# A change to a kernel

A Trainium2 kernel in raw Bass. Each change is traced through the code before it is run; then its result is given, and at the end why.

## The inputs

From the reference program:

~~~python
kernel_name = 'mk_lm_tower_d1_tok_ids4096_r4_ae824a'
~~~

The reference program's inputs, by name, type and shape:

~~~text
x: int32 [4, 1024]
mask_BS_i1_0: int32 [4, 1024]
mask_BS_i0_1: int32 [4, 1024]
L0_tok_weight: float32 [8000, 1024]
L0_tok_lora_A_cl: float32 [8000, 128]
L0_tok_lora_B_cl: float32 [128, 1024]
L0_tok_lora_A_lm: float32 [8000, 128]
L0_tok_lora_B_lm: float32 [128, 1024]
L0_tok_lora_A_cl_prime: float32 [8000, 128]
L0_tok_lora_B_cl_prime: float32 [128, 1024]
L0_attn_Wq: float32 [1024, 1024]
L0_attn_Wk: float32 [256, 1024]
L0_attn_Wv: float32 [256, 1024]
L0_attn_Wo: float32 [1024, 1024]
L0_ffn_up: float32 [16, 64, 256]
L0_ffn_down: float32 [16, 256, 64]
L0_ffn_perm: int32 [1024]
~~~

## The kernel

This version passes the check below. Parts that the changes do not touch are left out, as marked.

~~~python
import concourse.bass as bass
from concourse import mybir
from contextlib import ExitStack
F32 = mybir.dt.float32
F32R = mybir.dt.float32r
I32 = mybir.dt.int32
ALU = mybir.AluOpType
ACT = mybir.ActivationFunctionType
AX_X = mybir.AxisListType.X
P = 128
B, S, D = 4, 1024, 1024
V, R = 8000, 128
NH, NKV = 32, 8
HD = D // NH
GQ = NH // NKV
T = S // P
KT = D // P
H = S // 2
FH, FD, FM = 16, 64, 256
MT = 2 + NKV
SCALE = float(HD) ** -0.5
EPS = 1e-5
NEG = -3.0e38
C_B, C_V, C_M, C_O, C_U, NCHUNK = 0, 4, 6, 16, 24, 28
# ... lines 25 to 27 left out
PIECES = [(qt, kh, j) for qt in range(T) for kh in range(qt // 4 + 1) for j in range(GQ)]
NPIECE = len(PIECES)
FIRST = 4 * GQ
USES = [("P", k) for k in range(FIRST + 2)] + [("T", 0)] + [("P", k) for k in range(FIRST + 2, NPIECE)] + [("T", 1)]
# ... lines 32 to 37 stand in the diff
    q0 = max(H * qh, P * kt)
    return q0, H * (qh + 1) - q0
def uses_of(n):
    first = sum(SPREAD[:n])
    return list(range(first, first + SPREAD[n]))
def piece_width(k):
    qt, kh, _ = PIECES[k]
# ... lines 45 to 47 left out
def program(nc, ids, mask1, mask0, table_w, table_a1, table_a23, chunks, down, cos, sin, perm_up, perm_down, out):
    with ExitStack() as ctx:
        def sb(name, shape, dt=F32):
            return ctx.enter_context(nc.sbuf_tensor(name, shape, dt))
        def sem(name):
            return ctx.enter_context(nc.semaphore(name))
        qk_dram = nc.dram_tensor("qk_dram", (2, MT * P, S), F32, kind="Internal").ap()
        y_dram = nc.dram_tensor("y_dram", (2 * D, S), F32, kind="Internal").ap()
        z_dram = nc.dram_tensor("z_dram", (D, S), F32, kind="Internal").ap()
        m_dram = nc.dram_tensor("m_dram", (2, 2, 2, FIRST, P), F32, kind="Internal").ap()
        h = sb("h", [P, T, D])
        x_hi = sb("x_hi", [P, KT, S], F32R)
        x_lo = sb("x_lo", [P, KT, S], F32R)
        ring = sb("ring", [P, 8, 1024], F32R)
        kst = sb("kst", [P, 2, S], F32R)
        work = sb("work", [P, 3, GQ, H])
        v_all = sb("v_all", [P, T, NKV * HD])
        vg = sb("vg", [P, 2, T, HD])
# ... lines 66 to 76 stand in the diff
        stats = sb("stats", [P, T, 2, 6])
        mv = sb("mv", [P, T, 2])
        ve = sb("ve", [P, T])
        sd = sb("sd", [P, T])
        rstd = sb("rstd", [P, T])
        nwt = sb("nwt", [P, T])
        mx = sb("mx", [P, 2, GQ, T, 3])
        negm = sb("negm", [P, 2, 2, FIRST])
        m_hi = sb("m_hi", [FIRST, 2, P], F32R)
# ... lines 86 to 118 stand in the diff
        raw_in = [sem(f"raw_in{u}") for u in range(2)]
# ... lines 120 to 126 stand in the diff
        emb_ps = sem("emb_ps")
        h_set = sem("h_set")
        st_set = sem("st_set")
        mv_set = sem("mv_set")
        ln_ve = sem("ln_ve")
        ln_sd = sem("ln_sd")
        ln_nw = sem("ln_nw")
        y_set = sem("y_set")
        y_ps = sem("y_ps")
        y_hi = sem("y_hi")
        y_lo = sem("y_lo")
        v_ps = sem("v_ps")
        v_set = sem("v_set")
# ... lines 140 to 164 left out
        o_lo = sem("o_lo")
        op_ps = sem("op_ps")
# ... lines 167 to 179 stand in the diff
        f_set = sem("f_set")
        stored = sem("stored")
# ... lines 182 to 187 left out
        @block.sync
        def _(sp):
# ... lines 190 to 197 stand in the diff
                sp.dma_start(raw[:, u, :], chunks[bass.ds(c, 1), :, :].rearrange("o p n -> (o p) n")).then_inc(raw_in[u], 16)
            def load_group(b, g, u, x):
                cols = slice(H * x, H * x + H)
                for row, half in ((0, 0), (1, 1), (2, 0)):
                    sp.dma_start(f32(ring[HD * row:HD * row + HD, 4 * u:4 * u + GQ, cols]),
                                 qk_dram[half, bass.ds((2 + g) * P, P), cols].rearrange("(j d) n -> d j n", d=HD)).then_inc(qk_in[u][x], 16)
# ... lines 204 to 206 left out
            def max_rows(gi, u, x):
                gate(mx_rd, gi * NUSE + USES.index(("T", x)) + 3)
                sp.dma_start(m_dram[0, u, x, :, :], f32(m_hi[:, x, :])).then_inc(m_st, 16)
                sp.dma_start(m_dram[1, u, x, :, :], f32(m_lo[:, x, :])).then_inc(m_st, 16)
                gate(m_st, (gi * 2 + x + 1) * 32)
# ... lines 212 to 221 stand in the diff
                        gate(p_lo, (b * MT + m) * 2 + hf + 3)
                        for x, src in ((0, r_hi), (1, r_lo)):
                            sp.dma_start(qk_dram[x, bass.ds(m * P, P), H * hf:H * hf + H], f32(src[:, hf, :])).then_inc(p_out[hf], 16)
# ... lines 225 to 232 left out
                for m in range(6, MT):
# ... lines 234 to 236 left out
                    if m == 8:
                        max_rows(b * NKV, 0, 0)
                for hf in range(2):
                    gate(p_out[hf], (b + 1) * (MT * 32) + 32)
                for x in range(2):
                    load_group(b, 1, 1, x)
                max_rows(b * NKV, 0, 1)
                def group(g, u, ahead=True):
                    gi = b * NKV + g
                    max_rows(gi + 1, 1 - u, 0)
                    if ahead:
                        gate(st_ps, gi * NSTEP + 8)
                        load_group(b, g + 2, u, 0)
                        gate(st_ps, gi * NSTEP + NSTEP)
                        load_group(b, g + 2, u, 1)
                    max_rows(gi + 1, 1 - u, 1)
                with sp.Fori(0, 3) as gg:
# ... lines 254 to 263 stand in the diff
                with sp.Fori(0, T) as t:
                    gate(y_lo, (b * 2 + 1) * T + t + 3)
# ... lines 266 to 271 stand in the diff
                for x in range(4):
                    cols = slice(2 * P * x, 2 * P * x + 2 * P)
                    sp.dma_start(z_sb[:, :, cols], z_dram[:, cols].rearrange("(k p) n -> p k n", p=P)).then_inc(z_in[x], 16)
                with sp.Fori(0, T) as t:
# ... lines 276 to 282 stand in the diff
            pool.sem_inc(p_lo, 2)
            pool.sem_inc(o_lo, 2)
            pool.memset(ident[:], 0.0).then_inc(consts, 1)
# ... lines 286 to 292 left out
            pool.wait_ge(idx_ok, 1)
            def gate(s, value):
                pool.wait_ge(s, value)
                pool.sem_inc(gate_pool, 1)
# ... lines 297 to 317 stand in the diff
                def rotated_lo(m, hf):
                    gate(p_hi, (b * MT + m) * 2 + hf + 1)
                    pool.tensor_tensor(r_lo[:, hf, :], r_cos[:, hf, :], f32(r_hi[:, hf, :]), ALU.subtract).then_inc(p_lo, 1)
# ... lines 321 to 330 left out
                def group(g, u, first=False, last=False):
                    gi = b * NKV + g
                    for n in range(NSTEP):
                        if n in DIAG:
                            gate(e_set, gi * NSTEP + n + 2)
                            pool.affine_select(out=work[:, n % 3, :, 0:P], in_=work[:, n % 3, :, 0:P], compare_op=ALU.is_ge,
                                               fill=0.0, base=0, pattern=[[0, GQ], [1, P]], channel_multiplier=-1).then_inc(e_mask, 1)
                        if n == 2 and not first:
                            split_attn(g - 1, 1)
                        if n == 3 and not last:
                            if not first:
                                gate(o_ps, gi * 2)
# ... lines 343 to 348 stand in the diff
                    col = x_lo[:, bass.ds(g, 1), H * qh:H * qh + H].rearrange("p o n -> p (o n)")
                    src = x_hi[:, bass.ds(g, 1), H * qh:H * qh + H].rearrange("p o n -> p (o n)")
                    pool.tensor_tensor(col, attn[:, qh, :], f32(src), ALU.subtract).then_inc(o_lo, 1)
                gate(v_set, (b + 1) * T + 4)
                values(0, 0)
                group(0, 0, first=True)
                with pool.Fori(0, 3) as gg:
                    group(gg * 2 + 1, 1)
# ... lines 357 to 384 stand in the diff
            act.sem_inc(e_set, 1)
            act.sem_inc(gel_set, 2)
            def gate(s, value):
                act.wait_ge(s, value)
                act.sem_inc(gate_act, 1)
# ... lines 390 to 418 stand in the diff
                    act.activation(r_hi[:, hf, :], r_cos[:, hf, :], ACT.Copy).then_inc(p_hi, 1)
                with act.Fori(0, MT // 2 - 1) as mm:
                    for u in range(2):
                        rotated_hi(mm * 2 + u, 0)
                        gate(p_ps, (b * MT + mm * 2 + u + 1) * 2)
                        split_hi(b, mm + 4, 2 + u, u)
                        rotated_hi(mm * 2 + u, 1)
# ... lines 426 to 432 stand in the diff
                        act.wait_ge(st_ps, gi * NSTEP + n + 1)
                        act.activation(work[:, n % 3, :, 0:w], ps[:, 0:GQ, 0:w], ACT.Exp, scale=SCALE).then_inc(e_set, 1)
                        if n == 1 and not first:
# ... lines 436 to 441 stand in the diff
                                   attn[:, qh, :], ACT.Copy).then_inc(o_hi, 1)
                group(0, first=True)
# ... lines 444 to 465 stand in the diff
            dve.sem_inc(h_set, 2)
            dve.sem_inc(y_lo, 2)
            dve.sem_inc(p_out[0], 32)
            dve.sem_inc(p_out[1], 32)
            dve.sem_inc(mx_rd, 2)
# ... lines 471 to 474 left out
            def gate(s, value):
                dve.wait_ge(s, value)
                dve.sem_inc(gate_dve, 1)
            chain = [0]
            def link(ins):
# ... lines 480 to 548 stand in the diff
                    gate(p_ps, r + 1)
                    bank = ps[:, 2 * u + hf, :]
                    v.tensor_tensor(r_sin[:, hf, :], bank, sin_sb[:, H * hf:H * hf + H], ALU.mult).then_inc(p_sin, 1)
                    v.tensor_tensor(r_cos[:, hf, :], bank, cos_sb[:, H * hf:H * hf + H], ALU.mult).then_inc(p_cos, 1)
# ... lines 553 to 602 left out
                def group(g, u, first=False, last=False):
                    for n in range(NSTEP):
                        todo = [] if last else uses_of(n)
                        for k in todo[:2]:
                            maximum(g + 1, 1 - u, k)
                        if n == 1 and not first:
                            normalise_attn(g - 1, 1)
                        if n == 3 + LAG:
                            normalise_attn(g, 0)
                        for k in todo[2:]:
                            maximum(g + 1, 1 - u, k)
                group(0, 0, first=True)
                with dve.Fori(0, 3) as gg:
                    group(gg * 2 + 1, 1)
# ... lines 617 to 634 stand in the diff
                        gate(z_out[u], (b * (FH // 4) + pp // 2) * 16)
                    gate(dn_ps, b * (FH // 2) + pp + 1)
                    v.tensor_copy(d_out[:, u, :], ps[:, 4 + 2 * u:6 + 2 * u, :].rearrange("p a n -> p (a n)")).then_inc(dn_set, 1)
                with dve.Fori(0, T // 2) as tt:
                    for u in range(2):
# ... lines 640 to 646 stand in the diff
            def gate(s, value):
                pe.wait_ge(s, value)
                pe.sem_inc(gate_pe, 1)
# ... lines 650 to 704 stand in the diff
                    terms = [(l, rr) for k in range(KT) for l, rr in halves(
                        hi(2 + u)[:, P * k:P * k + P], lo(2 + u)[:, P * k:P * k + P],
                        x_hi[:, k, H * hf:H * hf + H], x_lo[:, k, H * hf:H * hf + H])]
                    for k, (l, rr) in enumerate(terms):
                        last = mm_(ps[:, 2 * u + hf, :], l, rr, start=k == 0, stop=k == len(terms) - 1)
# ... lines 710 to 775 left out
                def group(g, u, own, half, first=False, last=False):
                    for n in range(NSTEP):
                        todo = shares([] if last else uses_of(n), 4)
                        def maxima(k):
                            for x in todo[k]:
                                maximum(g + 1, 1 - u, x, half)
                        maxima(0)
                        scores(g, u, n, own)
                        before = (g, u, n - LAG) if n >= LAG else (g - 1, 1 - u, NSTEP + n - LAG)
                        maxima(1)
                        if n >= LAG or not first:
                            weighted(*before, False)
                            maxima(2)
                            weighted(*before, True)
                        else:
                            maxima(2)
                        maxima(3)
# ... lines 793 to 796 left out
                group(7, 1, 3, 4, last=True)
                for n in range(NSTEP - LAG, NSTEP):
# ... lines 799 to 832 stand in the diff
                    for hf in range(2):
                        for m in range(2):
                            for e in range(2):
                                w0 = ((2 * pp + e) * 2 + m) * FD
                                last = mm_(ps[FD * e:FD * e + FD, 4 + 2 * (pp % 2) + hf, :], down_sb[:, w0:w0 + FD],
# ... lines 838 to 862 left out
    wv = a["L0_attn_Wv"].T.reshape(2, 4, P, 256).transpose(0, 2, 1, 3).reshape(2, P, 1024)
# ... lines 864 to 870 left out
    inv = (np.float32(1.0) / np.float32(10000.0) ** (np.arange(0, HD, 2, dtype=np.float32) / np.float32(HD))).astype(np.float32)
    ang = np.outer(np.arange(S, dtype=np.float32), inv).astype(np.float32)
    cos = np.tile(np.repeat(np.cos(ang).T, 2, 0), (4, 1)).astype(np.float32)
    sin = (np.tile(np.repeat(np.sin(ang).T, 2, 0), (4, 1)) * np.tile(np.array([[1.0], [-1.0]]), (64, 1))).astype(np.float32)
    perm = a["L0_ffn_perm"].astype(np.int32) if a["L0_ffn_perm"].dtype != np.int32 else a["L0_ffn_perm"]
    perm_up = np.tile(perm.reshape(FH, FD), (1, 2)).T
    perm_down = perm.reshape(FH // 2, P).T
# ... lines 878 to 893 left out
~~~

## The check

Each version is built for the chip and then run in the instruction-level simulator with its race detector on. The run must end, and the outputs must be finite and agree with the reference within bounds. A version can fail by a data race, a semaphore race, a deadlock, NaN or inf, wrong values, a read of memory that it has not written, or a refusal by the build. The simulator fills memory that was never written with NaN and refuses most reads of bytes that still belong to an earlier tile. The race detector takes semaphore waits and drains, with what follows from them, as order. Queue order serves between TensorE's matmuls and transposes, except in the row-tile case below; on another engine it does not order a compute instruction's write after an earlier compute instruction's read, whatever the distance. It also counts as data races, when nothing orders them, two engines on one PSUM bank and 32-partition quadrant, reads included; two matmuls from different row tiles of one tiling mode into one bank and quadrant; and two Pool instructions in which different Q7 cores both read or both write the same 16 partitions, the cores being counted from each operand's start partition. A wait on an engine's compute instruction covers its earlier compute instructions. Most reads of SBUF or PSUM bytes last written under another tensor's name are refused, padding included.

## Change 1, to the kernel above

~~~diff
--- before.py
+++ after.py
@@ -32,6 +32,8 @@
 NUSE = len(USES)
 SPREAD = [6, 4, 3, 2, 5, 5, 5, 5, 5, 4, 3, 3]
 START = [[], []] + [list(range(NUSE * n // 6, NUSE * (n + 1) // 6)) for n in range(6)]
+V_BANKS = [0, 1, 4, 5]
+V_TURNS = {0: T - 2, 3: T - 1}
 LAG = 2
 def step_range(n):
     qh, kt = STEPS[n]
@@ -66,11 +68,11 @@
         raw = sb("raw", [P, 2, 1024])
         cos_sb = sb("cos_sb", [P, S])
         sin_sb = sb("sin_sb", [P, S])
-        a_rows = sb("a_rows", [P, 2, 3 * R])
         attn = sb("attn", [P, 2, H])
+        r_hi = sb("r_hi", [P, 2, H], F32R)
         rden = sb("rden", [P, H // HD, HD])
+        a_own = sb("a_own", [P, 2, 3 * R], F32R)
         rcol = sb("rcol", [P, H // HD, 1])
-        r_hi = sb("r_hi", [P, 2, H], F32R)
         ident = sb("ident", [P, P])
         causal = sb("causal", [P, P])
         ones = sb("ones", [P, HD])
@@ -86,33 +88,43 @@
         m_lo = sb("m_lo", [FIRST, 2, P], F32R)
         idx_raw = sb("idx_raw", [P, 3, B * T], I32)
         idx_neg = sb("idx_neg", [P, 3, B * T], I32)
-        idx_all = sb("idx_all", [P, B * T, 3], I32)
-        idx_now = sb("idx_now", [P, 2, 3], I32)
+        idx_all = sb("idx_all", [P, 3, B * T + T // 2], I32)
+        w_now = sb("w_now", [P, T], I32)
+        a_now = sb("a_now", [P, 2, 2, T // 2], I32)
         pu = sb("pu", [P, FH], I32)
-        pu_now = sb("pu_now", [P, 2, 1], I32)
         pd = sb("pd", [P, FH // 2], I32)
-        pd_now = sb("pd_now", [P, 2, 1], I32)
         ps = ctx.enter_context(nc.psum_tensor("ps", [P, 8, 512], F32))
         r_lo = attn[:].bitcast(F32R)
+        attn_flat = attn[:].rearrange("p u n -> p (u n)")
+        a_rows = [attn_flat[:, 0:3 * R], attn_flat[:, 3 * R:6 * R], rden[:].rearrange("p c i -> p (c i)")[:, 0:3 * R],
+                  vg[:].rearrange("p u t n -> p (u t n)")[:, 0:3 * R]]
+        a_t = [a_own[:], r_hi[:].rearrange("p u n -> p (u n)")[:, 0:6 * R].rearrange("p (x n) -> p x n", x=2)]
         flat = work[:].rearrange("p a j n -> p (a j n)")
-        w_rows = flat[:, 0:2048].rearrange("p (u n) -> p u n", u=2)
         y = flat[:, 2048:4096].rearrange("p (u n) -> p u n", u=2)
         r_cos = flat[:, 0:1024].rearrange("p (u n) -> p u n", u=2)
         r_sin = flat[:, 1024:2048].rearrange("p (u n) -> p u n", u=2)
         r_swap = flat[:, 2048:3072].rearrange("p (u n) -> p u n", u=2)
         gel = flat[:, 0:4096].rearrange("p (a m n) -> p a m n", a=4, m=2)
         d_out = flat[:, 4096:6144].rearrange("p (u n) -> p u n", u=2)
-        kflat = kst[:].rearrange("p u n -> p (u n)")
-        a_t = kflat[:, 0:1536].rearrange("p (u x n) -> p u x n", u=2, x=2)
+        b_w = ring[:, 0:6, :].rearrange("p a n -> p (a n)").rearrange("p (c x n) -> p c x n", c=4, x=2)
         down_sb = v_all[:].rearrange("p t n -> p (t n)")
         z_sb = x_hi[:].bitcast(F32)
         def hi(s):
             return ring[:, 2 * s, :]
         def lo(s):
             return ring[:, 2 * s + 1, :]
+        def slot(c):
+            if c < C_V:
+                return b_w[:, c, 0, :], b_w[:, c, 1, :], 768
+            if c == C_V + 1:
+                return kst[:, 0, :], kst[:, 1, :], 1024
+            s = {C_V: 3, C_M: 2, C_M + 1: 3}[c]
+            return hi(s), lo(s), 1024
         def f32(ap):
             return ap.bitcast(F32)
         loaded = sem("loaded")
+        tables_in = sem("tables_in")
+        pu_set = sem("pu_set")
         consts = sem("consts")
         idx_ok = sem("idx_ok")
         prep = sem("prep")
@@ -120,7 +132,8 @@
         w_hi = sem("w_hi")
         w_lo = sem("w_lo")
         idx_cp = sem("idx_cp")
-        gathered = [sem(f"gathered{u}") for u in range(2)]
+        w_in = [sem(f"w_in{u}") for u in range(4)]
+        a_in = [sem(f"a_in{u}") for u in range(4)]
         at_ps = sem("at_ps")
         at_hi = sem("at_hi")
         at_lo = sem("at_lo")
@@ -167,13 +180,11 @@
         op_set = sem("op_set")
         y_out = sem("y_out")
         down_in = sem("down_in")
-        pu_cp = sem("pu_cp")
-        t_in = [sem(f"t_in{u}") for u in range(2)]
+        t_in = [sem(f"t_in{u}") for u in range(4)]
         up_ps = sem("up_ps")
         gel_set = sem("gel_set")
         dn_ps = sem("dn_ps")
         dn_set = sem("dn_set")
-        pd_cp = sem("pd_cp")
         z_out = [sem(f"z_out{u}") for u in range(2)]
         z_in = [sem(f"z_in{x}") for x in range(4)]
         f_ps = sem("f_ps")
@@ -190,8 +201,8 @@
             def gate(s, value):
                 sp.wait_ge(s, value)
                 sp.sem_inc(gate_sp, 1)
-            for dst, src in ((idx_raw[:, 0, :], ids), (idx_raw[:, 1, :], mask1), (idx_raw[:, 2, :], mask0),
-                             (cos_sb[:], cos), (sin_sb[:], sin), (pu[:], perm_up), (pd[:], perm_down)):
+            sp.sem_inc(stored, 16 * T)
+            for dst, src in ((idx_raw[:, 0, :], ids), (idx_raw[:, 1, :], mask1), (idx_raw[:, 2, :], mask0)):
                 sp.dma_start(dst, src).then_inc(loaded, 16)
             def load_chunk(b, c, u):
                 gate(w_lo, b * NCHUNK + c + 1)
@@ -212,10 +223,13 @@
                 for half in range(2):
                     sp.dma_start(f32(ring[96 + half:97 + half, 4 * u:4 * u + GQ, H * x:H * x + H]),
                                  m_dram[half, u, x, :, :].rearrange("(o j t) n -> o j (t n)", o=1, j=GQ)).then_inc(m_in[x], 16)
+            for c in range(C_M):
+                load_chunk(0, c, c % 2)
+                if c == 1:
+                    for dst, src in ((cos_sb[:], cos), (sin_sb[:], sin), (pu[:], perm_up), (pd[:], perm_down)):
+                        sp.dma_start(dst, src).then_inc(tables_in, 16)
             with sp.Fori(0, B) as b:
-                for c in range(6):
-                    load_chunk(b, c, c % 2)
-                for c in range(6, 10):
+                for c in range(C_M, 10):
                     load_chunk(b, c, c % 2)
                 def store(m):
                     for hf in range(2):
@@ -254,10 +268,10 @@
                     for u in range(2):
                         group(gg * 2 + u, u)
                 group(6, 0, ahead=False)
+                for c in range(18, 20):
+                    load_chunk(b, c, c % 2)
                 gate(o_ps, (b + 1) * (2 * NKV))
                 sp.dma_start(down_sb, down).then_inc(down_in, 16)
-                for c in range(18, 20):
-                    load_chunk(b, c, c % 2)
                 with sp.Fori(0, 4) as n:
                     for u in range(2):
                         load_chunk(b, n * 2 + u + 20, u)
@@ -266,6 +280,8 @@
                     for x, src in enumerate((x_hi, x_lo)):
                         sp.dma_start(y_dram[D * x:D * x + D, bass.ds(t * P, P)].rearrange("(k p) n -> p k n", p=P),
                                      f32(src[:, :, bass.ds(t * P, P)])).then_inc(y_out, 16)
+                for c in range(C_M):
+                    load_chunk(b + 1, c, c % 2)
                 gate(y_out, (b + 1) * (32 * T))
                 for u in range(2):
                     gate(z_out[u], (b + 1) * (16 * FH // 4))
@@ -276,7 +292,7 @@
                     gate(f_set, b * T + t + 3)
                     sp.dma_start(out[bass.ds((b * T + t) * P, P), :],
                                  h[:, bass.ds(t, 1), :].rearrange("p o n -> p (o n)")).then_inc(stored, 16)
-            sp.wait_ge(stored, 16 * B * T)
+            sp.wait_ge(stored, 16 * (B + 1) * T)
         @block.gpsimd
         def _(pool):
             pool.sem_inc(w_lo, 2)
@@ -297,21 +313,35 @@
             def split_lo(b, c, s, u):
                 gate(w_hi, b * NCHUNK + c + 1)
                 pool.tensor_tensor(lo(s), raw[:, u, :], f32(hi(s)), ALU.subtract).then_inc(w_lo, 1)
+            def first_lo(b, c):
+                dst_hi, dst_lo, n = slot(c)
+                gate(w_hi, b * NCHUNK + c + 1)
+                pool.tensor_tensor(dst_lo, raw[:, c % 2, 0:n], f32(dst_hi), ALU.subtract).then_inc(w_lo, 1)
+            def lora_rows(t):
+                u = t % 4
+                for dst, table, k in ((a_rows[u][:, 0:R], table_a1, 0), (a_rows[u][:, R:3 * R], table_a23, 1)):
+                    pool.indirect_dma_start(dst, None, table, bass.IndirectOffsetOnAxis(ap=a_now[:, t // 4, k, u:u + 1], axis=0)).then_inc(a_in[u], 16)
+            pool.tensor_copy(a_now[:, 0, :, :], idx_all[:, 1:3, 0:T // 2]).then_inc(idx_cp, 1)
+            pool.wait_ge(idx_cp, 1)
+            for t in range(4):
+                lora_rows(t)
+            for c in range(C_M):
+                first_lo(0, c)
             with pool.Fori(0, B) as b:
-                for c in range(4):
-                    split_lo(b, C_B + c, c, c % 2)
-                with pool.Fori(0, T // 2) as tt:
-                    for u in range(2):
-                        n = b * T + tt * 2 + u
-                        gate(h_set, n + 1)
-                        pool.tensor_copy(idx_now[:, u, :], idx_all[:, bass.ds(n, 1), :].rearrange("p o i -> p (o i)")).then_inc(idx_cp, 1)
-                        gate(idx_cp, n + 1)
-                        for k, (dst, table, rows) in enumerate(((w_rows[:, u, :], table_w, V), (a_rows[:, u, 0:R], table_a1, V),
-                                                               (a_rows[:, u, R:3 * R], table_a23, V))):
-                            pool.indirect_dma_start(dst, None, table, bass.IndirectOffsetOnAxis(ap=idx_now[:, u, k:k + 1], axis=0)).then_inc(gathered[u], 16)
-                for c, s in ((4, 0), (5, 1), (6, 2), (7, 3)):
-                    split_lo(b, c, s, c % 2)
-                gate(emb_ps, (b + 1) * T)
+                pool.tensor_copy(w_now[:], idx_all[:, 0, bass.ds(b * T, T)]).then_inc(idx_cp, 1)
+                pool.tensor_copy(a_now[:, 1, :, :], idx_all[:, 1:3, bass.ds(b * T + T // 2, T // 2)]).then_inc(idx_cp, 1)
+                gate(idx_cp, b * 3 + 3)
+                gate(stored, (b + 1) * (16 * T))
+                for t in range(T):
+                    if t >= 4:
+                        gate(h_set, b * T + t - 4 + 3)
+                    pool.indirect_dma_start(h[:, t, :], None, table_w, bass.IndirectOffsetOnAxis(ap=w_now[:, t:t + 1], axis=0)).then_inc(w_in[t % 4], 16)
+                    if t < 4:
+                        gate(at_ps, b * T + t + 1)
+                        lora_rows(t + 4)
+                for c in (C_M, C_M + 1):
+                    first_lo(b, c)
+                gate(v_ps, (b + 1) * T)
                 gate(w_lo, b * NCHUNK + 8 + 2)
                 pool.memset(f32(kst[96:98, :, :]), 1.0).then_inc(k_ones, 1)
                 gate(k_ones, b + 1)
@@ -343,6 +373,9 @@
                             values(g + 1, 1 - u)
                         if n == 8:
                             split_attn(g, 0)
+                        if last and n in (5, 6):
+                            c = C_O + n - 5
+                            split_lo(b, c, n - 5, c % 2)
                 def split_attn(g, qh):
                     k = (b * NKV + g) * 2 + qh
                     gate(o_hi, k + 1)
@@ -357,28 +390,35 @@
                     group(gg * 2 + 2, 0)
                 group(7, 1, last=True)
                 split_attn(7, 1)
-                for c in range(16, 20):
+                for c in range(18, 20):
                     split_lo(b, c, c - 16, c % 2)
                 with pool.Fori(0, 2) as nn:
                     for k in range(4):
                         split_lo(b, nn * 4 + 20 + k, k, k % 2)
                 gate(y_out, (b + 1) * (32 * T))
-                def gather(hh, u):
-                    pool.tensor_copy(pu_now[:, u, :], pu[:, bass.ds(hh, 1)]).then_inc(pu_cp, 1)
-                    gate(pu_cp, b * FH + hh + 1)
-                    pool.indirect_dma_start(f32(kst[:, u, :]), None, y_dram, bass.IndirectOffsetOnAxis(ap=pu_now[:, u, :], axis=0)).then_inc(t_in[u], 16)
-                for u in range(2):
-                    gather(u, u)
+                pool.wait_ge(pu_set, 1)
+                pool.tensor_copy(a_now[:, 0, :, :], idx_all[:, 1:3, bass.ds((b + 1) * T, T // 2)]).then_inc(idx_cp, 1)
+                gate(idx_cp, b * 3 + 4)
+                def gather(hh):
+                    pool.indirect_dma_start(f32(x_lo[:, hh % 4, :]), None, y_dram, bass.IndirectOffsetOnAxis(ap=pu[:, hh:hh + 1], axis=0)).then_inc(t_in[hh % 4], 16)
+                for hh in range(4):
+                    gather(hh)
                 for pp in range(FH // 2):
-                    for u in range(2):
-                        if pp < FH // 2 - 1:
-                            gate(up_ps, b * (2 * FH) + (2 * pp + u) * 2 + 2)
-                            gather(2 * pp + 2 + u, u)
+                    for hh in (2 * pp, 2 * pp + 1):
+                        if hh + 4 < FH:
+                            gate(up_ps, b * (2 * FH) + hh * 2 + 2)
+                            gather(hh + 4)
+                    if 2 <= pp < 6:
+                        lora_rows(pp - 2)
+                    for c in {3: (0,), 5: (1,), 6: (2,), 7: (3,)}.get(pp, ()):
+                        first_lo(b + 1, c)
                     gate(dn_set, b * (FH // 2) + pp + 3)
-                    pool.tensor_copy(pd_now[:, pp % 2, :], pd[:, pp:pp + 1]).then_inc(pd_cp, 1)
-                    gate(pd_cp, b * (FH // 2) + pp + 1)
-                    pool.indirect_dma_start(z_dram, bass.IndirectOffsetOnAxis(ap=pd_now[:, pp % 2, :], axis=0),
+                    pool.indirect_dma_start(z_dram, bass.IndirectOffsetOnAxis(ap=pd[:, pp:pp + 1], axis=0),
                                             d_out[:, pp % 2, :], None).then_inc(z_out[pp % 2], 16)
+                for c in range(C_V, C_M):
+                    first_lo(b + 1, c)
+            for u in range(4):
+                pool.wait_ge(a_in[u], (2 * B + 1) * 32)
         @block.scalar
         def _(act):
             act.sem_inc(v_set, 4)
@@ -390,29 +430,40 @@
             def split_hi(b, pair, s, u):
                 gate(raw_in[u], (b * (NCHUNK // 2) + pair + 1) * 16)
                 act.activation(hi(s), raw[:, u, :], ACT.Copy).then_inc(w_hi, 1)
-            def layernorm(b, which):
-                act.wait_ge(ln_ve, b * 2 + which + 1)
-                act.activation(sd[:], ve[:], ACT.Sqrt).then_inc(ln_sd, 1)
-                with act.Fori(0, T // 2) as tt:
-                    for u in range(2):
-                        t = tt * 2 + u
-                        gate(y_ps, (b * 2 + which) * T + t + 1)
-                        act.activation(x_hi[:, :, bass.ds(t * P, P)],
-                                       ps[:, 4 + 2 * u:6 + 2 * u, :].rearrange("p a (k n) -> p (a k) n", n=P), ACT.Copy).then_inc(y_hi, 1)
+            def first_hi(b, c):
+                dst_hi, _, n = slot(c)
+                gate(raw_in[c % 2], (b * (NCHUNK // 2) + c // 2 + 1) * 16)
+                act.activation(dst_hi, raw[:, c % 2, 0:n], ACT.Copy).then_inc(w_hi, 1)
+            def root(ln, t):
+                gate(ln_ve, ln * T + t + 1)
+                act.activation(sd[:, t:t + 1], ve[:, t:t + 1], ACT.Sqrt).then_inc(ln_sd, 1)
+            def stream_hi(ln, t, pair):
+                gate(y_ps, ln * T + t + 1)
+                act.activation(x_hi[:, :, P * t:P * t + P], ps[:, pair:pair + 2, :].rearrange("p a (k n) -> p (a k) n", n=P), ACT.Copy).then_inc(y_hi, 1)
+            for c in range(C_M):
+                first_hi(0, c)
             with act.Fori(0, B) as b:
-                for c in range(4):
-                    split_hi(b, c // 2, c, c % 2)
-                with act.Fori(0, T // 2) as tt:
-                    for u in range(2):
-                        act.wait_ge(at_ps, b * T + tt * 2 + u + 1)
-                        act.activation(a_t[:, u, 0, :], ps[:, u, 0:3 * R], ACT.Copy).then_inc(at_hi, 1)
+                def lora_hi(t):
+                    act.wait_ge(at_ps, b * T + t + 1)
+                    act.activation(a_t[t % 2][:, 0, :], ps[:, t % 2, 0:3 * R], ACT.Copy).then_inc(at_hi, 1)
+                ln = b * 2
+                lora_hi(0)
+                for t in range(T):
+                    if t < T - 1:
+                        lora_hi(t + 1)
+                    if t >= 1:
+                        root(ln, t - 1)
+                    if t >= 2:
+                        stream_hi(ln, t - 2, 6)
+                root(ln, T - 1)
                 act.wait_ge(emb_ps, (b + 1) * T)
-                for c in range(4, 8):
-                    split_hi(b, c // 2, c - 4, c % 2)
-                layernorm(b, 0)
+                first_hi(b, C_M)
                 for t in range(T):
                     act.wait_ge(v_ps, b * T + t + 1)
-                    act.activation(v_all[:, t, :], ps[:, 4 + t % 4, 0:NKV * HD], ACT.Copy).then_inc(v_set, 1)
+                    act.activation(v_all[:, t, :], ps[:, V_BANKS[t % 4], 0:NKV * HD], ACT.Copy).then_inc(v_set, 1)
+                    if t in V_TURNS:
+                        stream_hi(ln, V_TURNS[t], 6)
+                first_hi(b, C_M + 1)
                 def rotated_hi(m, hf):
                     gate(p_add, (b * MT + m) * 2 + hf + 1)
                     act.wait_ge(p_out[hf], (b * MT + m + 1) * 32)
@@ -426,7 +477,7 @@
                 for u in range(2):
                     rotated_hi(MT - 2 + u, 0)
                     rotated_hi(MT - 2 + u, 1)
-                def group(g, first=False):
+                def group(g, first=False, last=False):
                     gi = b * NKV + g
                     for n in range(NSTEP):
                         w = step_range(n)[1]
@@ -436,6 +487,8 @@
                             attn_hi(g - 1, 1)
                         if n == 7:
                             attn_hi(g, 0)
+                        if last and n in (4, 5):
+                            split_hi(b, C_O // 2, n - 4, n - 4)
                 def attn_hi(g, qh):
                     gate(o_nm, (b * NKV + g) * 2 + qh + 2)
                     act.activation(x_hi[:, bass.ds(g, 1), H * qh:H * qh + H].rearrange("p o n -> p (o n)"),
@@ -444,22 +497,36 @@
                 with act.Fori(0, 3) as gg:
                     group(gg * 2 + 1)
                     group(gg * 2 + 2)
-                group(7)
+                group(7, last=True)
                 attn_hi(7, 1)
                 gate(st_ps, (b + 1) * (NKV * NSTEP))
-                for c in range(16, 20):
+                for c in range(18, 20):
                     split_hi(b, c // 2, c - 16, c % 2)
-                with act.Fori(0, 2) as nn:
-                    for k in range(4):
-                        gate(op_ps, (b * 4 + nn * 2 + k // 2 + 1) * T)
-                        split_hi(b, nn * 2 + 10 + k // 2, k, k % 2)
-                layernorm(b, 1)
+                def next_hi(c):
+                    gate(op_ps, (b * 4 + (c - 20) // 2 + 1) * T)
+                    split_hi(b, c // 2, c % 4, c % 2)
+                for c in range(20, 26):
+                    next_hi(c)
+                ln = b * 2 + 1
+                for t in range(T + 2):
+                    if t < T:
+                        root(ln, t)
+                    else:
+                        next_hi(26 + t - T)
+                    if t >= 2:
+                        stream_hi(ln, t - 2, 4 + 2 * (t % 2))
                 for hh in range(FH):
+                    for c, done in {5: ((0, 3),), 9: ((1, 7),), 12: ((2, 11),), 13: ((3, 11),)}.get(hh, ()):
+                        gate(up_ps, b * (2 * FH) + 2 * done + 2)
+                        first_hi(b + 1, c)
                     for hf in range(2):
                         act.wait_ge(up_ps, b * (2 * FH) + 2 * hh + hf + 1)
                         if hh >= 2 and hf == 0:
                             act.wait_ge(dn_ps, b * (FH // 2) + hh // 2)
                         act.activation(gel[:, 2 * (hh % 2) + hf, :, :], ps[:, 2 * hf:2 * hf + 2, :], ACT.Gelu).then_inc(gel_set, 1)
+                gate(up_ps, (b + 1) * (2 * FH))
+                first_hi(b + 1, C_V)
+                first_hi(b + 1, C_V + 1)
         @block.vector
         def _(dve):
             v = nc.vector
@@ -480,69 +547,66 @@
                 chain[0] += 1
                 ins.then_inc(prep, 1)
                 dve.wait_ge(prep, chain[0])
-            dve.wait_ge(loaded, 7 * 16)
+            dve.wait_ge(loaded, 3 * 16)
             link(v.memset(mx[:], NEG))
             link(v.tensor_tensor(idx_raw[:, 1, :], idx_raw[:, 1, :], idx_raw[:, 0, :], ALU.mult))
             link(v.tensor_tensor(idx_raw[:, 2, :], idx_raw[:, 2, :], idx_raw[:, 0, :], ALU.mult))
             link(v.tensor_scalar(idx_neg[:], idx_raw[:], 0, V, ALU.is_lt, ALU.mult))
             link(v.tensor_tensor(idx_raw[:], idx_raw[:], idx_neg[:], ALU.add))
-            link(v.tensor_scalar(idx_all[:].rearrange("p n i -> p i n"), idx_raw[:], 0, V - 1, ALU.max, ALU.min))
-            link(v.tensor_scalar(pu[FD:P, :], pu[FD:P, :], D, None, ALU.add))
+            link(v.memset(idx_all[:, :, B * T:B * T + T // 2], 0))
+            v.tensor_scalar(idx_all[:, :, 0:B * T], idx_raw[:], 0, V - 1, ALU.max, ALU.min).then_inc(idx_ok, 1)
+            dve.wait_ge(tables_in, 4 * 16)
+            v.tensor_scalar(pu[FD:P, :], pu[FD:P, :], D, None, ALU.add).then_inc(pu_set, 1)
             dve.wait_ge(consts, 5)
-            dve.sem_inc(idx_ok, 1)
-            def tile_stats(t):
+            def tile_stats(ln, t):
+                n = ln * T + t
                 for k in range(2):
-                    v.bn_stats(out=stats[:, bass.ds(t, 1), k, :].rearrange("p o n -> p (o n)"),
-                               in_=h[:, bass.ds(t, 1), H * k:H * k + H].rearrange("p o n -> p (o n)")).then_inc(st_set, 1)
-            def layernorm(b, which):
-                ln = b * 2 + which
-                gate(st_set, (ln + 1) * (2 * T))
+                    v.bn_stats(out=stats[:, t, k, :], in_=h[:, t, H * k:H * k + H]).then_inc(st_set, 1)
+                gate(st_set, n * 2 + 2)
+                v.bn_aggr(out=mv[:, t, :], in_=stats[:, t, :, :].rearrange("p k s -> p (k s)")).then_inc(mv_set, 1)
+                gate(mv_set, n + 1)
+                v.tensor_scalar(ve[:, t:t + 1], mv[:, t, 1:2], EPS, None, ALU.add).then_inc(ln_ve, 1)
+            def normalise(ln, t):
+                n = ln * T + t
+                one, inv, nw = ve[:, t:t + 1], rstd[:, t:t + 1], nwt[:, t:t + 1]
+                gate(ln_sd, n + 1)
+                v.reciprocal(inv, sd[:, t:t + 1]).then_inc(ln_nw, 1)
+                gate(ln_nw, n * 4 + 1)
+                v.scalar_tensor_tensor(nw, inv, inv, one, ALU.mult, ALU.mult).then_inc(ln_nw, 1)
+                gate(ln_nw, n * 4 + 2)
+                v.tensor_scalar(nw, nw, -0.5, 1.5, ALU.mult, ALU.add).then_inc(ln_nw, 1)
+                gate(ln_nw, n * 4 + 3)
+                v.tensor_tensor(inv, inv, nw, ALU.mult).then_inc(ln_nw, 1)
+                gate(ln_nw, n * 4 + 4)
+                v.tensor_scalar(y[:, t % 2, :], h[:, t, :], mv[:, t, 0:1], inv, ALU.subtract, ALU.mult).then_inc(y_set, 1)
+            def stream_lo(ln, t, pair):
+                gate(y_hi, ln * T + t + 1)
+                cols = slice(P * t, P * t + P)
+                v.tensor_tensor(x_lo[:, :, cols], ps[:, pair:pair + 2, :].rearrange("p a (k n) -> p (a k) n", n=P),
+                                f32(x_hi[:, :, cols]), ALU.subtract).then_inc(y_lo, 1)
+            with dve.Fori(0, B) as b:
+                def lora_lo(t):
+                    u = t % 2
+                    gate(at_hi, b * T + t + 1)
+                    v.tensor_tensor(a_t[u][:, 1, :], ps[:, u, 0:3 * R], f32(a_t[u][:, 0, :]), ALU.subtract).then_inc(at_lo, 1)
+                lora_lo(0)
+                lora_lo(1)
                 for t in range(T):
-                    v.bn_aggr(out=mv[:, t, :], in_=stats[:, t, :, :].rearrange("p k s -> p (k s)")).then_inc(mv_set, 1)
-                gate(mv_set, (ln + 1) * T)
-                v.tensor_scalar(ve[:], mv[:, :, 1], EPS, None, ALU.add).then_inc(ln_ve, 1)
-                gate(ln_sd, ln + 1)
-                v.reciprocal(rstd[:], sd[:]).then_inc(ln_nw, 1)
-                gate(ln_nw, ln * 5 + 1)
-                v.tensor_tensor(nwt[:], rstd[:], rstd[:], ALU.mult).then_inc(ln_nw, 1)
-                gate(ln_nw, ln * 5 + 2)
-                v.tensor_tensor(nwt[:], nwt[:], ve[:], ALU.mult).then_inc(ln_nw, 1)
-                gate(ln_nw, ln * 5 + 3)
-                v.tensor_scalar(nwt[:], nwt[:], -0.5, 1.5, ALU.mult, ALU.add).then_inc(ln_nw, 1)
-                gate(ln_nw, ln * 5 + 4)
-                v.tensor_tensor(rstd[:], rstd[:], nwt[:], ALU.mult).then_inc(ln_nw, 1)
-                gate(ln_nw, ln * 5 + 5)
-                def normalise(t, u):
-                    gate(y_lo, ln * T + t + 1)
-                    v.tensor_scalar(y[:, u, :], h[:, bass.ds(t, 1), :].rearrange("p o n -> p (o n)"),
-                                    mv[:, bass.ds(t, 1), 0:1].rearrange("p o n -> p (o n)"), rstd[:, bass.ds(t, 1)],
-                                    ALU.subtract, ALU.mult).then_inc(y_set, 1)
-                def split(t, u):
-                    gate(y_hi, ln * T + t + 1)
-                    cols = bass.ds(t * P, P)
-                    v.tensor_tensor(x_lo[:, :, cols], ps[:, 4 + 2 * u:6 + 2 * u, :].rearrange("p a (k n) -> p (a k) n", n=P),
-                                    f32(x_hi[:, :, cols]), ALU.subtract).then_inc(y_lo, 1)
-                normalise(0, 0)
-                normalise(1, 1)
-                with dve.Fori(0, T // 2 - 1) as tt:
-                    for u in range(2):
-                        split(tt * 2 + u, u)
-                        normalise(tt * 2 + u + 2, u)
-                split(T - 2, 0)
-                split(T - 1, 1)
-            with dve.Fori(0, B) as b:
-                with dve.Fori(0, T // 2) as tt:
-                    for u in range(2):
-                        n = b * T + tt * 2 + u
-                        gate(at_hi, n + 1)
-                        v.tensor_tensor(a_t[:, u, 1, :], ps[:, u, 0:3 * R], f32(a_t[:, u, 0, :]), ALU.subtract).then_inc(at_lo, 1)
-                        gate(emb_ps, n + 1)
-                        v.scalar_tensor_tensor(h[:, bass.ds(tt * 2 + u, 1), :].rearrange("p o n -> p (o n)"),
-                                               ps[:, 2 + 2 * u:4 + 2 * u, :].rearrange("p a n -> p (a n)"), 2.0, w_rows[:, u, :],
-                                               ALU.mult, ALU.add).then_inc(h_set, 1)
-                        gate(h_set, n + 3)
-                        tile_stats(tt * 2 + u)
-                layernorm(b, 0)
+                    n = b * T + t
+                    gate(w_in[t % 4], (b * 2 + t // 4 + 1) * 16)
+                    gate(emb_ps, n + 1)
+                    pair = 2 + 2 * (t % 2)
+                    v.scalar_tensor_tensor(h[:, t, :], ps[:, pair:pair + 2, :].rearrange("p a n -> p (a n)"), 2.0, h[:, t, :],
+                                           ALU.mult, ALU.add).then_inc(h_set, 1)
+                    gate(h_set, n + 3)
+                    tile_stats(b * 2, t)
+                    if t + 2 < T:
+                        lora_lo(t + 2)
+                    if t >= 2:
+                        stream_lo(b * 2, t - 2, 6)
+                    normalise(b * 2, t)
+                for t in (T - 2, T - 1):
+                    stream_lo(b * 2, t, 6)
                 def rotate(m, u, hf):
                     r = (b * MT + m) * 2 + hf
                     gate(p_lo, r + 1)
@@ -617,18 +681,22 @@
                     group(gg * 2 + 2, 0)
                 group(7, 1, last=True)
                 normalise_attn(7, 1)
-                def add_output(n, t):
+                def add_output(n, t, bank):
                     cols = h[:, t, bass.ds(n * 256, 256)]
                     gate(op_ps, (b * 4 + n) * T + t + 1)
-                    v.tensor_tensor(cols, ps[:, t, 0:256], cols, ALU.add).then_inc(op_set, 1)
+                    v.tensor_tensor(cols, ps[:, bank, 0:256], cols, ALU.add).then_inc(op_set, 1)
                 with dve.Fori(0, 3) as n:
                     for t in range(T):
-                        add_output(n, t)
+                        add_output(n, t, t)
                 for t in range(T):
-                    add_output(3, t)
+                    add_output(3, t, t % 4)
                     gate(op_set, (b * 4 + 3) * T + t + 1 + 8)
-                    tile_stats(t)
-                layernorm(b, 1)
+                    tile_stats(b * 2 + 1, t)
+                    if t >= 2:
+                        stream_lo(b * 2 + 1, t - 2, 4 + 2 * (t % 2))
+                    normalise(b * 2 + 1, t)
+                for t in (T - 2, T - 1):
+                    stream_lo(b * 2 + 1, t, 4 + 2 * (t % 2))
                 for pp in range(FH // 2):
                     u = pp % 2
                     if pp >= 2:
@@ -640,7 +708,6 @@
                         row = h[:, bass.ds(tt * 2 + u, 1), :].rearrange("p o n -> p (o n)")
                         gate(f_ps, b * T + tt * 2 + u + 1)
                         v.tensor_tensor(row, ps[:, 2 * u:2 * u + 2, :].rearrange("p a n -> p (a n)"), row, ALU.add).then_inc(f_set, 1)
-                gate(stored, (b + 1) * (16 * T))
         @block.tensor
         def _(pe):
             mm_ = nc.tensor.matmul
@@ -650,55 +717,58 @@
             pe.wait_ge(consts, 5)
             def halves(lhs_hi, lhs_lo, rhs_hi, rhs_lo):
                 return ((lhs_hi, rhs_hi), (lhs_lo, rhs_hi), (lhs_hi, rhs_lo))
-            def layernorm(ln):
-                with pe.Fori(0, T // 2) as tt:
-                    for u in range(2):
-                        n = ln * T + tt * 2 + u
-                        pe.wait_ge(y_set, n + 1)
-                        pe.wait_ge(y_lo, n + 1)
-                        for k in range(KT):
-                            last = nc.tensor.transpose(ps[:, 4 + 2 * u + k // 4, P * (k % 4):P * (k % 4) + P], y[:, u, P * k:P * k + P], ident[:])
-                        last.then_inc(y_ps, 1)
+            def turn_stream(ln, t, pair, ahead):
+                n = ln * T + t
+                pe.wait_ge(y_set, n + 1)
+                pe.wait_ge(y_lo, n + 3 - ahead)
+                for k in range(KT):
+                    last = nc.tensor.transpose(ps[:, pair + k // 4, P * (k % 4):P * (k % 4) + P], y[:, t % 2, P * k:P * k + P], ident[:])
+                last.then_inc(y_ps, 1)
             with pe.Fori(0, B) as b:
-                gate(w_lo, b * NCHUNK + 4 + 2)
-                def turn_rows(tt, u):
-                    pe.wait_ge(gathered[u], (b * (T // 2) + tt + 1) * 48)
+                def turn_rows(t):
+                    pe.wait_ge(a_in[t % 4], (b * 2 + t // 4 + 1) * 32)
                     for k in range(3):
-                        last = nc.tensor.transpose(ps[:, u, R * k:R * k + R], a_rows[:, u, R * k:R * k + R], ident[:])
+                        last = nc.tensor.transpose(ps[:, t % 2, R * k:R * k + R], a_rows[t % 4][:, R * k:R * k + R], ident[:])
                     last.then_inc(at_ps, 1)
-                def embed(tt, u):
-                    n = b * T + tt * 2 + u
+                def embed(t):
+                    u = t % 2
+                    n = b * T + t
                     pe.wait_ge(at_lo, n + 1)
                     pe.wait_ge(h_set, n + 1)
                     for c in range(4):
                         dst = ps[:, 2 + 2 * u + c // 2, 256 * (c % 2):256 * (c % 2) + 256]
                         terms = [(l, r) for k in range(3) for l, r in halves(
-                            a_t[:, u, 0, R * k:R * k + R], a_t[:, u, 1, R * k:R * k + R],
-                            hi(c)[:, 256 * k:256 * k + 256], lo(c)[:, 256 * k:256 * k + 256])]
+                            a_t[u][:, 0, R * k:R * k + R], a_t[u][:, 1, R * k:R * k + R],
+                            b_w[:, c, 0, 256 * k:256 * k + 256], b_w[:, c, 1, 256 * k:256 * k + 256])]
                         for k, (l, r) in enumerate(terms):
                             last = mm_(dst, l, r, start=k == 0, stop=k == len(terms) - 1)
                     last.then_inc(emb_ps, 1)
-                turn_rows(0, 0)
-                with pe.Fori(0, T // 2 - 1) as tt:
-                    turn_rows(tt, 1)
-                    embed(tt, 0)
-                    turn_rows(tt + 1, 0)
-                    embed(tt, 1)
-                turn_rows(T // 2 - 1, 1)
-                embed(T // 2 - 1, 0)
-                embed(T // 2 - 1, 1)
-                layernorm(b * 2)
-                pe.wait_ge(y_lo, (b * 2 + 1) * T + 2)
-                pe.wait_ge(h_set, (b + 1) * T + 2)
-                pe.wait_ge(w_lo, b * NCHUNK + 6 + 2)
+                pe.wait_ge(f_set, b * T + 1)
+                turn_rows(0)
+                pe.wait_ge(f_set, b * T + 2)
+                pe.wait_ge(w_lo, b * NCHUNK + C_V + 2)
                 for t in range(T):
+                    if t < T - 1:
+                        turn_rows(t + 1)
+                    embed(t)
+                    if t >= 2:
+                        turn_stream(b * 2, t - 2, 6, 1)
+                pe.wait_ge(w_lo, b * NCHUNK + C_M + 2)
+                for t in range(T):
+                    if t == 2:
+                        pe.wait_ge(h_set, (b + 1) * T + 2)
+                    pe.wait_ge(y_lo, b * 2 * T + t + 3)
                     pe.wait_ge(v_set, b * T + t + 1)
+                    wv = ((hi(3), lo(3)), (kst[:, 0, :], kst[:, 1, :]))
                     terms = [(l, r) for k in range(KT) for l, r in halves(
                         x_hi[:, k, P * t:P * t + P], x_lo[:, k, P * t:P * t + P],
-                        hi(k // 4)[:, 256 * (k % 4):256 * (k % 4) + 256], lo(k // 4)[:, 256 * (k % 4):256 * (k % 4) + 256])]
+                        *(w[:, 256 * (k % 4):256 * (k % 4) + 256] for w in wv[k // 4]))]
                     for k, (l, r) in enumerate(terms):
-                        last = mm_(ps[:, 4 + t % 4, 0:256], l, r, start=k == 0, stop=k == len(terms) - 1)
+                        last = mm_(ps[:, V_BANKS[t % 4], 0:256], l, r, start=k == 0, stop=k == len(terms) - 1)
                     last.then_inc(v_ps, 1)
+                    if t in V_TURNS:
+                        turn_stream(b * 2, V_TURNS[t], 6, 1)
+                gate(v_set, b * T + 6 + 4)
                 def projection(m, u, hf, uses=()):
                     r = (b * MT + m) * 2 + hf
                     pe.wait_ge(p_lo, r + 1)
@@ -799,34 +869,39 @@
                     weighted(7, 1, n, False)
                     weighted(7, 1, n, True)
                 gate(o_lo, (b + 1) * (2 * NKV) + 2)
-                with pe.Fori(0, 2) as nn:
-                    for nu in range(2):
-                        n = nn * 2 + nu
-                        pe.wait_ge(w_lo, b * NCHUNK + C_O + n * 2 + 2 + 2)
-                        for t in range(T):
-                            pe.wait_ge(op_set, (b * 4 + n) * T + t + 1)
-                            terms = [(l, r) for k in range(KT) for l, r in halves(
-                                x_hi[:, k, P * t:P * t + P], x_lo[:, k, P * t:P * t + P],
-                                hi(2 * nu + k // 4)[:, 256 * (k % 4):256 * (k % 4) + 256],
-                                lo(2 * nu + k // 4)[:, 256 * (k % 4):256 * (k % 4) + 256])]
-                            for k, (l, r) in enumerate(terms):
-                                last = mm_(ps[:, t, 0:256], l, r, start=k == 0, stop=k == len(terms) - 1)
-                            last.then_inc(op_ps, 1)
-                gate(op_set, (b + 1) * 32 + 8)
-                layernorm(b * 2 + 1)
+                def output(n, nu, t, bank, read):
+                    pe.wait_ge(op_set, (b * 4 + n) * T + read)
+                    terms = [(l, r) for k in range(KT) for l, r in halves(
+                        x_hi[:, k, P * t:P * t + P], x_lo[:, k, P * t:P * t + P],
+                        hi(2 * nu + k // 4)[:, 256 * (k % 4):256 * (k % 4) + 256],
+                        lo(2 * nu + k // 4)[:, 256 * (k % 4):256 * (k % 4) + 256])]
+                    for k, (l, r) in enumerate(terms):
+                        last = mm_(ps[:, bank, 0:256], l, r, start=k == 0, stop=k == len(terms) - 1)
+                    last.then_inc(op_ps, 1)
+                for n in range(3):
+                    pe.wait_ge(w_lo, b * NCHUNK + C_O + n * 2 + 2 + 2)
+                    for t in range(T):
+                        output(n, n % 2, t, t, t + 1)
+                pe.wait_ge(w_lo, b * NCHUNK + C_O + 6 + 2 + 2)
+                for t in range(T):
+                    output(3, 1, t, t % 4, t + 1 if t < 4 else t + 5)
+                    if t >= 2:
+                        turn_stream(b * 2 + 1, t - 2, 4 + 2 * (t % 2), 2)
+                for t in (T - 2, T - 1):
+                    turn_stream(b * 2 + 1, t, 4 + 2 * (t % 2), 2)
                 pe.wait_ge(y_lo, (b * 2 + 2) * T + 2)
                 pe.wait_ge(down_in, (b + 1) * 16)
                 pe.wait_ge(w_lo, b * NCHUNK + NCHUNK + 2)
                 for pp in range(FH // 2):
                     for e in range(2):
                         hh = 2 * pp + e
-                        pe.wait_ge(t_in[e], (b * (FH // 2) + pp + 1) * 16)
+                        pe.wait_ge(t_in[hh % 4], (b * (FH // 4) + hh // 4 + 1) * 16)
                         for hf in range(2):
                             pe.wait_ge(gel_set, b * (2 * FH) + 2 * hh + hf + 1)
                             for m in range(2):
                                 w0 = FM * (hh % 4) + P * m
                                 for k, w in enumerate((hi(hh // 4), lo(hh // 4))):
-                                    last = mm_(ps[:, 2 * hf + m, :], w[:, w0:w0 + P], kst[:, e, H * hf:H * hf + H], start=k == 0, stop=k == 1)
+                                    last = mm_(ps[:, 2 * hf + m, :], w[:, w0:w0 + P], x_lo[:, hh % 4, H * hf:H * hf + H], start=k == 0, stop=k == 1)
                             last.then_inc(up_ps, 1)
                     pe.wait_ge(dn_set, b * (FH // 2) + pp + 1)
                     pe.wait_ge(gel_set, b * (2 * FH) + 4 * pp + 4 + 2)
~~~

### Trace

1. Hunks in order.
- Constants: `V_BANKS`, `V_TURNS`.
- Tiles: `a_rows` becomes views of `attn`, `rden`, `vg`; `a_own` is added; `a_t[1]` is a view of `r_hi`; `idx_all` is transposed and padded to 36; `w_now` and `a_now` are new; `b_w` and `slot` are views of `ring` and `kst`.
- Semaphores: `tables_in`, `pu_set`, `w_in`, `a_in`, four `t_in`.
- SP: `stored` starts at 128; the first six chunks move before the loop and to its tail; chunks 18 and 19 move earlier.
- Pool: word rows are gathered into `h`, lora rows prefetched, FFN gathers go to `x_lo`, next-batch splits sit in the FFN.
- ACT, DVE, PE: layernorm becomes per tile and is interleaved; V uses banks 0, 1, 4, 5; output n=3 uses banks t%4.

2. Space. 32768×4 (h, x_hi, x_lo, ring) + 8192 kst + 24576 work + 8192 v_all + 2048 vg + 8192 raw + 8192 cos/sin = 190464. Then a_own 3072, attn 4096, r_hi 4096, rden 2048, rcol 64, ident/causal/ones 1152: 204992. Statistics, maxima and m rows add 3648; index tiles 1392: 210032. The usable space is about 208 KiB, and growth is about 104 bytes. It fits.

3. Startup. Does SP block DVE? `load_chunk(0, 0)` and `(0, 1)` gate `w_lo` at 1 and 2, met by `pool.sem_inc(w_lo, 2)`, so the tables are issued before chunk 2. DVE sets `idx_ok` before waiting `tables_in`, so Pool can split chunk 0. `pd` is covered too: Pool waits `pu_set`, which follows all four table loads.

4. Index counts. `idx_cp` has 1 from the prologue, then 3 per trip: gates `b*3+3` and `b*3+4` match. The last `(b + 1) * T` slice is 32:36, written by the memset. Rewriting `w_now` and `a_now[:, 1]` follows the earlier DMAs through `w_in`/`a_in`, PE, and `gate(v_ps, ...)`.

5. Gathers into `h`. `gate(stored, (b + 1) * (16 * T))`: 128 at b=0 from the SP increment, 256 at b=1 after eight stores. `w_in[t % 4]` is reused only after h_set shows tile t-4 added (offset 2), so never two in flight on one semaphore. DVE waits 16 then 32 at b=0. `lora_rows(t + 4)` follows `at_ps` of t, whose transposes read that buffer. The end wait (2·4+1)·32 = 288 equals nine pairs.

6. Lora aliases. Are attn, rden and vg free at pp=2..5? Pool passed `gate(y_out, ...)`, which follows the second layernorm, hence all attention work. `r_lo`, rden and vg are next written after PE's last `turn_rows` and V. For `r_hi`, `rotated_hi` comes after ACT's `act.wait_ge(emb_ps, (b+1)*T)`. ACT's `lora_hi(t+1)` overwrites the buffer of embed(t-1), but needs turn_rows(t+1), which PE issues afterwards; matmuls complete in order according to the Trainium skill's TensorE page.

7. Embedding PSUM. turn_rows(t+1) writes bank (t+1)%2, last read by lora_lo(t-1); embed(t-1) already waited `at_lo`. embed(t) needs `h_set >= b*T+t+1`, meaning tile t-2 was added. The stream uses banks 6 and 7 with `y_lo >= n+2`, meaning tile n-1 was read. At a new batch, `f_set >= b*T+1` covers tile 6 (banks 0, 1; offset 2, as SP's `+ 3` shows), and `+2` covers tile 7.

8. Is there a cycle in that pipeline? At DVE t=2: lora_lo(4) needs lora_hi(4) in ACT trip 3, after root(1) and stream_hi(0) in trip 2. Those need ve(1), already computed, and turn_stream(0), needing y_set 0 and embed(2). embed(2) needs h_set of tile 0. turn_rows(4) follows in PE trip 3. DVE normalise(2) then gets root(2) from ACT trip 3. At t=7, ACT leaves root(7) after the loop, and DVE's last two stream_lo take stream_hi from V trips 0 and 3. No cycle.

9. V. Tile t waits `y_lo >= 16b+t+3`, covering tiles 0..t; tile 7 gets its turn after V3. Banks 4 and 5 wait all `h_set` at t=2. `v_set` offset 4 gives tile t-4. `gate(v_set, b * T + 6 + 4)` covers tiles 0..5, freeing banks 0 and 1 for projection. Tiles 6 and 7 in banks 4 and 5 are copied by ACT before any rotated_hi; from r=2 on, PE's `p_lo` implies that. kst holds V chunk 5, so Pool's memset now waits `v_ps`.

10. Chunks 16 and 17 in group 7. They write slots 0 and 1, ring rows 0..3, the u=0 group buffer. Group 7 is u=1; ACT at n=4 has waited st_ps of group 7, so group 6 scores are done. The last group has no further maxima and no load ahead. Their raw loads lie in lines left out; SP's 18 and 19 gate on their lo halves.

11. Output n=3. For t<4 `op_set >= 24+t+1` less 8 is (n=2, t) read; for t>=4, `t+5` less 8 is (3, t-4) read. Do turns in banks 4 to 7 meet unread n=2 sums? `y_set` of tile 0 follows all n=2 adds on DVE, and the instruction's completion covers them. Two alternating pairs need tile n-2 read: `y_lo >= n+1`. Columns of x_hi/x_lo for tile t-2 have no reader after output(3, t-2). Chunks 24, 25 wait n=2, chunks 26, 27 wait n=3; their slots match.

12. Newton chain. `ln_nw` has four increments per tile and gates n*4+1..4. nw = inv·inv·ve, then -0.5x+1.5, as before. `y` rewritten at t follows stream_lo(t-2), hence the transposes. mv and rstd are rewritten at the next layernorm, after y_hi waits that follow y_set.

13. FFN. gather(hh+4) waits both halves of hh; `t_in[hh % 4]` reaches (4b+hh//4+1)·16. x_lo is free: Pool waited `y_out`.
Chunk 0 covers ring words 0..1535, slot 0, after hh 3; chunk 1 covers 1536..3071, after hh 7; chunks 2 and 3 reach 6143, slot 2, after hh 11. The gates say 3, 7, 11, 11. Slot 3 and kst wait for all.

14. Cycle there? Pool pp=3 waits chunk 0's hi, emitted by ACT at hh=5, before up hh=7, already required by its gather. ACT at hh=12 needs raw chunk 2, loaded after lo 0 at pp=3; at hh=13, chunk 3 after lo 1 at pp=5. Pool pp=5 needs up hh=11 and copy 4, neither needing ACT beyond hh=10. Chunk 4 follows lo 2 (pp=6), chunk 5 lo 3 (pp=7). SP then passes y_out and z_out. At b=3 the extra chunks are loaded and consumed likewise, so nothing hangs.

15. Weighing. No suspicion led to a failure. The riskiest new access is next-batch chunks overwriting FFN weights in `ring`, closed by `gate(up_ps, b * (2 * FH) + 2 * done + 2)`; next is chunk 16 in group 7, closed by the st_ps wait. The forecast is a pass, with the remaining risk in lines left out.

Verdict before the run: it passes the check (chance of passing: 84 in 100).

### Result

The version passed the check.

## Why change 1 passed

A near version failed with a data race:

~~~text
RaceCondition: Single-core race (core 0)
READ(raw) without proper synchronization with prior op WRITE(raw) that updates raw_in0 to 176, but this READ only waited on raw_in0 >= 160. The prior op is SDMA packets on HWDGE queue of SP (qSPDynamicHW) engines 0,1,2,3,4,5,6,7,8,9,10,11,12,13,14,15 (#227 on engine 0).
Prior Instruction I-615 :  SP DMACopy out=[dt.float32@raw_set:[[2048, 128], [1, 1024]]] in=[dt.float32@chunks_dram_set+2359296:[[1024, 128], [1, 1024]]] queue=qSPDynamicHW mode=Copy oob_is_err=True cce_op=AluOpType.bypass single_packet=False ant_dge_precooked=True  update:S[raw_in0]+=16
[cut]
~~~

From that version to this one:

~~~diff
--- before.py
+++ after.py
@@ -256,6 +256,4 @@
                     load_group(b, 1, 1, x)
                 max_rows(b * NKV, 0, 1)
-                for c in range(16, 18):
-                    load_chunk(b, c, c % 2)
                 def group(g, u, ahead=True):
                     gi = b * NKV + g
@@ -505,12 +503,15 @@
                 for c in range(18, 20):
                     split_hi(b, c // 2, c - 16, c % 2)
-                with act.Fori(0, 2) as nn:
-                    for k in range(4):
-                        gate(op_ps, (b * 4 + nn * 2 + k // 2 + 1) * T)
-                        split_hi(b, nn * 2 + 10 + k // 2, k, k % 2)
+                def next_hi(c):
+                    gate(op_ps, (b * 4 + (c - 20) // 2 + 1) * T)
+                    split_hi(b, c // 2, c % 4, c % 2)
+                for c in range(20, 26):
+                    next_hi(c)
                 ln = b * 2 + 1
                 for t in range(T + 2):
                     if t < T:
                         root(ln, t)
+                    else:
+                        next_hi(26 + t - T)
                     if t >= 2:
                         stream_hi(ln, t - 2, 4 + 2 * (t % 2))
~~~

The even half of `raw` is counted in `raw_in[0]`, 16 per load, and `split_hi(b, pair, s, u)` waits `(b * (NCHUNK // 2) + pair + 1) * 16`. By the code, this holds only if each chunk is loaded exactly once.

In batch 0, even chunks 0 to 18 are ten loads, so chunk 18 should bring the count to 160, which `split_hi(b, 9, ...)` awaits. The message's write starts at 2359296 = 18 × 131072, so it is chunk 18, yet it reaches 176: eleven loads. The extra one is chunk 16 from the removed `for c in range(16, 18)` on SP. Its other load lies in lines left out, but the count proves it. The blamed read is likely chunk 18's split, released at 160 by the load before. Here that loop is gone and 160 means chunk 18.

The second hunk closes a cycle that was not run. With all eight splits ahead of `root`, ACT would wait `op_ps` at 32 in batch 0. PE would stop at 27, since `turn_stream(0)` after `output(3, 2)` needs `y_set`, hence `root(ln, 0)`. Now `next_hi(26)` and `next_hi(27)` follow all eight roots.

On a chip. No chip run of this version is shown, and a pass in the simulator leaves that open.

The trace in hindsight. The forecast was right. 

Steps 10, 11 and 14 carry the verdict, but neither of the two closest dangers was tested. Step 10 says of chunks 16 and 17 that their "raw loads lie in lines left out" and never sets the load count against the `raw_in` values. The result and the near run's 176 settle that they are loaded once. Step 8 walks only the first layernorm for a cycle. Step 11 notes that chunks 26 and 27 wait for n=3, but does not ask where ACT issues them relative to `root`. That order, eight roots first, avoids the stall at 27 of 32.

To carry over. When chunk loads and their splits move between places in a kernel with counted DMA semaphores, count the loads per semaphore up to each wait, and check that no wait for a whole stage stands ahead of work that the stage itself needs.
